# A change to a kernel

A Trainium2 kernel in Tile for eight cores. Each change is traced through the code before it is run; then its result is given, and at the end why.

## The inputs

From the reference program:

~~~python
kernel_name = 'mk_sandwich_d1_jaxref_r8_1535c7'
~~~

The reference program's inputs, by name, type and shape, before any split over the cores:

~~~text
L0_attn_x: bfloat16 [4, 512, 256]
L0_attn_q_project: bfloat16 [2048, 256]
L0_attn_k_project: bfloat16 [512, 256]
L0_attn_v_project: bfloat16 [512, 256]
L0_attn_q_bias: bfloat16 [2048]
L0_attn_k_bias: bfloat16 [512]
L0_attn_v_bias: bfloat16 [512]
L0_attn_o_project: bfloat16 [256, 2048]
L0_attn_ln_weight: bfloat16 [256]
L0_ffn_ln1_w: bfloat16 [256]
L0_ffn_wq: bfloat16 [256, 2048]
L0_ffn_wk: bfloat16 [256, 512]
L0_ffn_wv: bfloat16 [256, 512]
L0_ffn_wo: bfloat16 [2048, 256]
L0_ffn_ln2_w: bfloat16 [256]
L0_ffn_gate_w: bfloat16 [256, 8]
L0_ffn_w1: bfloat16 [8, 256, 1024]
L0_ffn_w2: bfloat16 [8, 1024, 256]
L0_ffn_w3: bfloat16 [8, 256, 1024]
~~~

## The kernel

This version passes the check below. Parts that the changes do not touch are left out, as marked.

~~~python
import numpy as np
import concourse.bass as bass
from concourse import mybir
from concourse.dve_ops import TENSOR_MUL_SAT
from concourse.replica_groups import get_hbm_peer
BF = mybir.dt.bfloat16
FH = mybir.dt.float16
F32 = mybir.dt.float32
I32 = mybir.dt.int32
AF = mybir.ActivationFunctionType
OP = mybir.AluOpType
AX = mybir.AxisListType
ENG = mybir.EngineType
ALL = [list(range(8))]
SHIFT2 = 14.0
R1_MAX = 4.0
def input_shard_spec():
    return {
        "L0_attn_x": (("core_a", "core_b"), None, None),
        "L0_attn_q_project": ("hbm", None),
        "L0_attn_k_project": ("hbm", None),
        "L0_attn_v_project": ("hbm", None),
        "L0_attn_q_bias": ("hbm",),
        "L0_attn_k_bias": ("hbm",),
        "L0_attn_v_bias": ("hbm",),
        "L0_attn_o_project": (None, "hbm"),
        "L0_ffn_wq": (None, "hbm"),
        "L0_ffn_wk": (None, "hbm"),
        "L0_ffn_wv": (None, "hbm"),
        "L0_ffn_wo": ("hbm", None),
    }
def _consts():
    S, D = 512, 128
# ... lines 34 to 50 left out
def _bounds():
    n = (np.arange(4)[None, :] * 128 + np.arange(128)[:, None] + 1).astype(np.float64)
    return (np.exp(80.4) / n).astype(np.float32)
def kernel(tc, ins, outs):
# ... lines 55 to 57 left out
    I = {k.replace("L0_", ""): v for k, v in ins.items()}
    con_d = nc.inline_tensor(_consts(), name="k_consts")
    f32_d = nc.inline_tensor(np.concatenate([np.eye(128, dtype=np.float32), _bounds()], 1), name="k_constf")
    with tc.sbuf_pool(name="wp", bufs=1) as wp, tc.sbuf_pool(name="sp", bufs=1) as sp, \
            tc.sbuf_pool(name="rp", bufs=2) as rp:
        nc.scalar.preload_act_table_set("natural_log_exp_and_others")
        con = wp.tile([128, 2304], FH, name="con")
        constf = wp.tile([128, 132], F32, name="constf")
        vrow = wp.tile([16, 128], BF, name="vrow")
        vb = wp.tile([1, 256], BF, name="vb")
        wrow = wp.tile([128, 256], BF, name="wrow")
        gw = wp.tile([128, 2, 8], BF, name="gw")
        wq = wp.tile([128, 2, 1024], BF, name="wq")
        wk = wp.tile([128, 2, 256], BF, name="wk")
        wv = wp.tile([128, 2, 256], BF, name="wv")
        wo = wp.tile([128, 8, 256], BF, name="wo")
        w1 = wp.tile([128, 8, 2, 1024], BF, name="w1")
        w3 = wp.tile([128, 8, 2, 1024], BF, name="w3")
        w2 = wp.tile([128, 8, 8, 256], BF, name="w2")
        identb = wp.tile([128, 128], BF, name="identb")
        ones1 = wp.tile([1, 128], BF, name="ones1")
        onesf = wp.tile([128, 1], F32, name="onesf")
        epsc = wp.tile([128, 4], F32, name="epsc")
        vecf = wp.tile([128, 16], F32, name="vecf")
        gwf = wp.tile([128, 2, 8], F32, name="gwf")
        cnt = wp.tile([128, 4], F32, name="cnt")
        ident, rotT, maskn = con[:, 0:128], con[:, 128:256], con[:, 256:384]
        cos, sin = con[:, 384:896], con[:, 896:1408]
        tri, ones, iota, keep = con[:, 1408:1536], con[:, 1536:1664], con[:, 1664:2176], con[:, 2176:2304]
        identf = constf[:, 0:128]
        fl2 = lambda t: t[:].rearrange("p t c -> p (t c)")
        vpid = nc.vector.snap(nc.vector.partition_id())
        own = nc.vector.snap((vpid % 2) * 256)
        own1 = nc.vector.snap(vpid % 2)
        own2 = nc.vector.snap((vpid % 2) * 2)
        T, A, V = nc.tensor, nc.scalar, nc.vector
# ... lines 94 to 96 left out
        def stats(mv, src, t):
            st = rp.tile([128, 6], F32, name="st", bufs=4)
            nc.vector.bn_stats(st[:], src)
            nc.vector.bn_aggr(mv[:, t, :], st[:])
        def rsq(dst, src, n, eps_i, scale=1.0):
            lg = rp.tile([128, 4], F32, name="lg")
            nc.scalar.activation(lg[:, :n], src, AF.Ln, bias=epsc[:, eps_i:eps_i + 1], scale=scale)
            nc.scalar.activation(dst, lg[:, :n], AF.Exp, scale=-0.5)
        def center(dst, src, mv, r, t):
            nc.vector.tensor_scalar(dst, src, mv[:, t, 0:1], r[:, t:t + 1], OP.subtract, OP.mult)
        def count_good():
            t1 = rp.tile([128, 32], F32, name="t1", bufs=1)
            t2 = rp.tile([128, 2, 16, 2], F32, name="t2", bufs=1)
            r1 = rin1[:].rearrange("p h a b i -> p (h a b i)")
            r2 = rin2[:].rearrange("p h a b i -> p h (a b) i")
            hi2 = constf[:, 128:132].rearrange("p (h i) -> p h i", h=2).unsqueeze(2).broadcast_to([128, 2, 16, 2])
            nc.vector.tensor_scalar(t1[:], r1, R1_MAX, None, OP.is_le)
            nc.vector.scalar_tensor_tensor(t1[:], r1, 1e-9, t1[:], OP.is_ge, OP.mult, accum_out=cnt[:, 0:1])
            nc.vector.tensor_tensor(t2[:], r2, hi2, OP.is_le)
            t2f, r2f = t2[:].rearrange("p h a i -> p (h a i)"), rin2[:].rearrange("p h a b i -> p (h a b i)")
            nc.vector.scalar_tensor_tensor(t2f, r2f, float(np.exp(-80.0)), t2f, OP.is_ge, OP.mult, accum_out=cnt[:, 1:2])
        rin1 = wp.tile([128, 2, 4, 2, 2], F32, name="rin1")
        rin2 = wp.tile([128, 2, 8, 2, 2], F32, name="rin2")
        def body(exact):
            X = "x" if exact else ""
            x_sb = sp.tile([128, 4, 256], BF, name="x_sb")
            kw = sp.tile([128, 2, 256], BF, name="kw", tag="x1p0")
            vw = sp.tile([128, 2, 256], BF, name="vw", tag="x1p1")
            qw = sp.tile([128, 8, 256], BF, name="qw", tag="O1_1")
            ow = sp.tile([128, 2, 1024], BF, name="ow", tag="OT1_1")
            xr = x[0].rearrange("(t p) c -> p t c", p=128)
            rows = lambda nm: I[nm].rearrange("(n p) c -> p n c", p=128)
            def load_expert(e, after=None):
                for w, nm in ((w1, "ffn_w1"), (w3, "ffn_w3"), (w2, "ffn_w2")):
                    if after is not None:
                        nc.gpsimd.tensor_copy(w[:, e, 0, 0:1], after)
                    nc.sync.dma_start(out=w[:, e], in_=I[nm][e].rearrange("(n p) c -> p n c", p=128))
# ... lines 134 to 141 left out
            nc.sync.dma_start(out=qw[:, 0:4], in_=rows("attn_q_project")[:, 0:4])
            nc.sync.dma_start(out=vw[:], in_=rows("attn_v_project"))
            if not exact:
                nc.sync.dma_start(out=con[:, 384:1408], in_=con_d[:, 384:1408])
            nc.sync.dma_start(out=qw[:, 4:8], in_=rows("attn_q_project")[:, 4:8])
            nc.sync.dma_start(out=ow[:], in_=rows("attn_o_project"))
            if not exact:
                nc.sync.dma_start(out=constf[:], in_=f32_d[:, :])
                nc.sync.dma_start(out=gw[:], in_=rows("ffn_gate_w"))
                nc.sync.dma_start(out=wk[:], in_=rows("ffn_wk"))
                nc.sync.dma_start(out=wv[:], in_=rows("ffn_wv"))
                for k in range(2):
                    for g in range(2):
                        for a in range(2):
                            nc.sync.dma_start(out=wq[:, k].rearrange("p (g m a d) -> p g a m d", g=2, a=2, m=4)[:, g, a],
                                              in_=I["ffn_wq"].rearrange("(k p) (g a m d) -> k p g a m d", k=2, g=2, a=2, m=4)[k, :, g, a])
                nc.sync.dma_start(out=wo[:], in_=rows("ffn_wo"))
                nc.sync.dma_start(out=con[:, 1408:2304], in_=con_d[:, 1408:2304])
                nc.sync.dma_start(out=wrow[:], in_=I["ffn_ln2_w"][:].partition_broadcast(128))
                for e in range(3):
                    load_expert(e)
                nc.vector.memset(ones1[:], 1.0)
                nc.vector.memset(onesf[:], 1.0)
                for i, v in enumerate((1e-5, 1e-5 * 1e-6, 1e-5 * 1e-5, -SHIFT2)):
                    nc.vector.memset(epsc[:, i:i + 1], v)
                nc.vector.tensor_copy(identb[:], ident)
            def out_proj(OTh, wT, dst, ps):
                po = ps.tile([128, 2, 256], F32, name="po", tag="pt")
                for i in range(2):
                    for c in range(8):
                        nc.tensor.matmul(po[:, i, :], lhsT=OTh[:, c, i * 128:(i + 1) * 128], rhs=wT[:, c, :], start=(c == 0), stop=(c == 7))
                nc.scalar.copy(dst[:], po[:])
            def transpose_chunks(O_h, OTh, c0, ps):
                pt = ps.tile([128, 4, 256], FH, name="ptO", tag="pt")
                for c in range(4):
                    for i in range(2):
                        nc.tensor.transpose(pt[:, c, i * 128:(i + 1) * 128], O_h[:, i, (c0 + c) * 128:(c0 + c + 1) * 128], ident)
                nc.vector.tensor_copy(OTh[:, c0:c0 + 4, :], pt[:])
            def run_units(units, hooks):
                for u in units[:2]:
                    u[0]()
                for n, u in enumerate(units):
                    if n + 2 < len(units):
                        units[n + 2][0]()
                    if u[1]:
                        u[1]()
                    for f in hooks.get(n, ()):
                        f()
            class Layer:
                def __init__(s, D, qf, kf, vf, scale, bias, P_dt, O, rin, heads, ps):
                    s.D, s.qf, s.kf, s.vf, s.scale, s.bias, s.P_dt, s.O, s.rin, s.heads, s.ps = D, qf, kf, vf, scale, bias, P_dt, O, rin, heads, ps
                def scores(s, pr, hf, j0, st):
                    pX = s.ps.tile([128, 2, 512], F32, name="pX")
                    P = rp.tile([128, 2, 512], s.P_dt, name=f"P{s.D}", tag="P", bufs=4)
# ... lines 196 to 212 left out
                def weighted(s, pr, hf, st):
                    D = s.D
                    pO = None
                    for a in range(2):
                        if pO is None or D == 128:
                            pO = s.ps.tile([128, 512], F32, name="pO")
                        hh = s.heads(pr)[a]
                        o0 = 0 if D == 128 else a * 2 * (D + 1)
                        for ii in range(2):
                            i = 2 * hf + ii
                            for j in range(i + 1):
                                P = st[j - j % 2]
# ... lines 225 to 231 left out
                def norm(s, pO, hf, pr, aa):
                    D, na = s.D, len(aa)
                    ov = pO[:, 0:na * 2 * (D + 1)].rearrange("p (a b c) -> p a b c", a=na, b=2)
                    ri = s.rin[:, hf, pr, aa[0]:aa[0] + na, :]
                    nc.vector.reciprocal(ri, ov[:, :, :, D])
                    h0, h1 = s.heads(pr)[aa[0]], s.heads(pr)[aa[-1]]
                    dst = s.O[hf][:].rearrange("p i (h d) -> p h i d", d=D)[:, h0:h1 + 1:max(h1 - h0, 1)]
                    nc.vector.tensor_tensor(dst, ov[:, :, :, 0:D], ri.unsqueeze(3).broadcast_to([128, na, 2, D]), OP.mult)
                def units(s):
                    np_ = 512 // s.D
                    us = []
                    for hf in range(2):
                        for pr in range(np_):
                            st = {}
                            if hf:
                                us.append((lambda pr=pr, hf=hf, st=st: s.scores(pr, hf, 0, st), None))
                            us.append((lambda pr=pr, hf=hf, st=st: s.scores(pr, hf, 2 * hf, st), lambda pr=pr, hf=hf, st=st: s.weighted(pr, hf, st)))
                    return us
                def exact(s):
                    D = s.D
                    for pr in range(512 // D):
                        for hh in s.heads(pr):
                            negm = rp.tile([128, 4], BF, name="negm")
                            for i in range(4):
                                pS = s.ps.tile([128, 512], F32, name="pS", tag="pt")
# ... lines 257 to 261 left out
                            for j in range(4):
                                if j % 2 == 0:
                                    Ps.append(rp.tile([128, 2, 512], BF, name="Px", tag="P", bufs=4))
                                pT = s.ps.tile([128, 2, 512], F32, name="pT", tag="pX")
# ... lines 266 to 271 left out
                            for i in range(4):
                                pO = s.ps.tile([128, 512], F32, name="pOx", tag="pO")
                                for j in range(i + 1):
                                    nc.tensor.matmul(pO[:, 0:D + 1], lhsT=Ps[j // 2][:, j % 2, i * 128:(i + 1) * 128], rhs=s.vf(hh, j), start=(j == 0), stop=(j == i))
                                ri = rp.tile([128, 1], F32, name="ri")
                                nc.vector.reciprocal(ri[:], pO[:, D:D + 1])
                                nc.vector.tensor_scalar(s.O[i // 2][:, i % 2, hh * D:(hh + 1) * D], pO[:, 0:D], ri[:], None, OP.mult)
            qT = sp.tile([128, 8, 512], FH, name="qT")
            kT = sp.tile([128, 2, 512], FH, name="kT")
            v1 = sp.tile([128, 4, 2, 129], FH, name="v1")
            oT = wp.tile([128, 8, 256], BF, name="oT")
            qwT = sp.tile([128, 2, 1024], BF, name="qwT", tag="q2")
            kvT = sp.tile([128, 2, 512], BF, name="kvT", tag="k2")
            O1 = [sp.tile([128, 2, 1024], FH, name=f"O1_{i}", tag=f"O1_{i}") for i in range(2)]
            OT1 = [sp.tile([128, 8, 256], FH, name=f"OT1_{i}", tag=f"OT1_{i}") for i in range(2)]
            part = [sp.tile([128, 2, 256], FH, name=f"part_{i}", tag=f"part_{i}") for i in range(2)]
            recv = [sp.tile([128, 2, 256], FH, name=f"recv_{i}") for i in range(2)]
            mv = wp.tile([128, 4, 2], F32, name="mv0")
            r = wp.tile([128, 4], F32, name="r0")
            xn = sp.tile([128, 4, 256], FH, name="xn", tag="av0")
            hT = sp.tile([128, 2, 512], FH, name="hT", tag="av1")
            nc.vector.memset(v1[:, :, :, 128:129], 1.0)
            av = [sp.tile([128, 2, 256], F32, name=f"av{i}", tag=f"av{i}") for i in range(2)]
            x1p = [sp.tile([128, 2, 256], F32, name=f"x1p{i}", tag=f"x1p{i}") for i in range(2)]
            xn2 = [sp.tile([128, 2, 256], FH, name=f"xn2_{i}", tag=f"xn2_{i}") for i in range(2)]
            hT2 = [sp.tile([128, 2, 256], FH, name=f"hT2_{i}") for i in range(2)]
            mva = [wp.tile([128, 2, 2], F32, name=f"mva{i}") for i in range(2)]
            mvb = [wp.tile([128, 2, 2], F32, name=f"mvb{i}") for i in range(2)]
            ra = [wp.tile([128, 2], F32, name=f"ra{i}") for i in range(2)]
            rh = [wp.tile([128, 2], F32, name=f"rh{i}") for i in range(2)]
            q2 = sp.tile([128, 8, 512], FH, name="q2", tag="q2")
            k2 = sp.tile([128, 2, 512], FH, name="k2", tag="k2")
            v2 = sp.tile([128, 4, 4, 65], FH, name="v2")
            O2 = [sp.tile([128, 2, 1024], FH, name=f"O2_{i}", tag=f"O1_{i}") for i in range(2)]
            OT2 = [sp.tile([128, 8, 256], FH, name=f"OT2_{i}", tag=f"OT1_{i}") for i in range(2)]
            part2 = [sp.tile([128, 2, 256], FH, name=f"part2_{i}", tag=f"part_{i}") for i in range(2)]
            recv2 = [sp.tile([128, 256], FH, name=f"recv2_{i}") for i in range(2)]
            h = sp.tile([128, 2, 256], F32, name="h")
            x1o = sp.tile([128, 2, 256], F32, name="x1o")
            nc.vector.memset(v2[:, :, :, 64:65], 1.0)
            def swap(nm, dst, src, src_of, dst_cols):
                if exact:
                    every = sp.tile([128, 8, 512], FH, name="every", tag="qT")
                    with tc.collective(replica_groups=ALL, shared_outs=[every[:]], sems=1, stream=nm + X) as cc:
                        cc.remote_dma_broadcast_einops(every[:], fl2(src), remote_sem=cc.sems[0], repeat="R p f -> S p R f")
                        cc.wait_inc(cc.sems[0], 16, acquire=[every[:]])
                    off = nc.vector.snap((vpid // 2) * 1024 + (1 - vpid % 2) * 512 + (0 if dst_cols == 512 else own))
                    nc.vector.tensor_copy(dst, every[:].rearrange("p r f -> p (r f)")[:, bass.ds(off, dst_cols)])
                    return
                with tc.collective(replica_groups=ALL, shared_outs=[dst], sems=1, stream=nm) as cc:
                    for arm in tc.SwitchCoreId([ENG.Pool], n=128):
                        peer = get_hbm_peer(arm.pa)
                        cc.remote_dma(dst, src_of(arm.logical % 2), remote_sem=cc.sems[0], pid=peer.peer_pid, routing_id=peer.peer_routing_id, dma_engine_mask=peer.peer_dma_mask)
                    cc.wait_inc(cc.sems[0], 16, acquire=[dst])
            def send_pair(hf):
                swap(f"e1{hf}", fl2(recv[hf]), part[hf], lambda p: fl2(part[hf]), 512)
            def send_own(hf):
                swap(f"e2{hf}", recv2[hf][:], part2[hf], lambda p: part2[hf][:, 1 - p, :], 256)
            with tc.psum_pool(name="psB" + X, bufs=2, reuse_waits="tile") as ps:
                def wtrans(src, k, n4, dst, ev):
                    pt = ps.tile([128, 512], BF, name="ptw", tag="pt")
                    for n in range(4):
                        nc.tensor.transpose(pt[:, n * 128:(n + 1) * 128], src(n, k), identb[:])
                    ev(dst, pt[:])
                def norm_x(hf):
                    for t in (2 * hf, 2 * hf + 1):
                        stats(mv, x_sb[:, t, :], t)
                    rsq(r[:, 2 * hf:2 * hf + 2], mv[:, 2 * hf:2 * hf + 2, 1], 2, 1, 1.0 + 1e-6)
                    for t in (2 * hf, 2 * hf + 1):
                        center(xn[:, t, :], x_sb[:, t, :], mv, r, t)
                def trans_x(hf):
                    pt = ps.tile([128, 2, 256], FH, name="pth", tag="pt")
                    for t in range(2):
                        for k in range(2):
                            nc.tensor.transpose(pt[:, k, t * 128:(t + 1) * 128], xn[:, 2 * hf + t, k * 128:(k + 1) * 128], ident)
                    for k in range(2):
                        nc.vector.tensor_scalar(hT[:, k, hf * 256:(hf + 1) * 256], pt[:, k, :], vecf[:, 10 + k:11 + k], None, OP.mult)
                def kv_trans(w, c):
                    pt = ps.tile([128, 2, 256], BF, name="ptk", tag="pt")
                    for k in range(2):
                        for n in range(2):
                            nc.tensor.transpose(pt[:, k, n * 128:(n + 1) * 128], w[:, n, k * 128:(k + 1) * 128], identb[:])
                    nc.scalar.copy(kvT[:, :, c:c + 256], pt[:])
# ... lines 355 to 357 left out
                if not exact:
                    pvr = ps.tile([128, 16], BF, name="pvr", tag="pt")
# ... lines 360 to 364 left out
                def rope_a(n, wT, c0, bcol):
                    pq = ps.tile([128, 2, 512], F32, name="pq", tag="pX")
                    qbs[n] = rp.tile([128, 2, 512], FH, name="qb2", tag="P", bufs=4)
                    for a in range(2):
                        for k in range(2):
                            nc.tensor.matmul(pq[:, a, :], lhsT=wT[:, k, c0 + a * 128:c0 + a * 128 + 128], rhs=hT[:, k, :], start=(k == 0), stop=(k == 1))
                        nc.scalar.activation(qbs[n][:, a, :], pq[:, a, :], AF.Identity, bias=vecf[:, bcol + a:bcol + a + 1])
                def rope_b(n, dst):
                    qb = qbs[n]
                    t1 = rp.tile([128, 2, 512], FH, name="ropet1", tag="ropet1")
                    t2 = rp.tile([128, 2, 512], FH, name="ropet2", tag="ropet2")
                    (nc.gpsimd if n in (1, 3) else nc.vector).tensor_mul(t1[:], qb[:], cos.unsqueeze(1).broadcast_to([128, 2, 512]))
                    for a in range(2):
                        pr = ps.tile([128, 512], F32, name="pr", tag="pO")
                        nc.tensor.matmul(pr[:], lhsT=rotT, rhs=qb[:, a, :], start=True, stop=True)
                        nc.vector.tensor_mul(t2[:, a, :], pr[:], sin)
                    nc.vector.tensor_add(dst, t1[:], t2[:])
                def qtrans(hb, k):
                    wtrans(lambda n, k: qw[:, hb * 4 + n, k * 128:(k + 1) * 128], k, 4, qwT[:, k, hb * 512:(hb + 1) * 512], nc.scalar.copy)
                def v_proj(t):
                    pv = ps.tile([128, 256], F32, name="pv", tag="pt")
                    for k in range(2):
                        nc.tensor.matmul(pv[:], lhsT=hT[:, k, t * 128:(t + 1) * 128], rhs=kvT[:, k, 256:512], start=(k == 0), stop=False)
                    nc.tensor.matmul(pv[:], lhsT=ones1[:], rhs=vb[:], start=False, stop=True)
                    nc.scalar.copy(v1[:, t, :, 0:128], pv[:].rearrange("p (a b) -> p a b", a=2))
                def o_trans(c):
                    pt = ps.tile([128, 512], BF, name="pto", tag="pt")
                    for cc in range(2):
                        for m in range(2):
                            nc.tensor.transpose(pt[:, cc * 256 + m * 128:cc * 256 + (m + 1) * 128], ow[:, m, (2 * c + cc) * 128:(2 * c + cc + 1) * 128], identb[:])
                    nc.scalar.copy(oT[:, 2 * c:2 * c + 2, :], pt[:].rearrange("p (a b) -> p a b", a=2))
# ... lines 396 to 417 left out
                def late_consts():
                    if exact:
                        return
                    pvr = ps.tile([128, 16], BF, name="pvr2", tag="pt")
                    nc.tensor.transpose(pvr[:], vrow[:], identb[0:16, 0:16])
                    nc.vector.tensor_copy(vecf[:, 12:16], pvr[:, 12:16])
                    for k in range(2):
                        nc.vector.tensor_scalar(gwf[:, k, :], gw[:, k, :], vecf[:, 14 + k:15 + k], None, OP.mult)
                def ln_mid(hf):
                    def s1():
                        for t in range(2):
                            nc.vector.tensor_add(av[hf][:, t, :], part[hf][:, t, :], recv[hf][:, t, :])
                            stats(mva[hf], av[hf][:, t, :], t)
                        if not exact:
                            for e in ((3, 4), (5, 6, 7))[hf]:
                                load_expert(e, recv[hf][:, 0, 0:1])
                    def s3():
                        for t in range(2):
                            nc.vector.scalar_tensor_tensor(x1p[hf][:, t, :], av[hf][:, t, :], ra[hf][:, t:t + 1], x_sb[:, 2 * hf + t, :], OP.mult, OP.add)
                            stats(mvb[hf], x1p[hf][:, t, :], t)
                    def s5():
                        for t in range(2):
                            center(xn2[hf][:, t, :], x1p[hf][:, t, :], mvb[hf], rh[hf], t)
                    return [s1, lambda: rsq(ra[hf][:], mva[hf][:, :, 1], 2, 0), s3, lambda: rsq(rh[hf][:], mvb[hf][:, :, 1], 2, 2, 1.0 + 1e-5), s5, lambda: trans_mid(hf)]
                def trans_mid(hf):
                    pt = ps.tile([128, 2, 256], FH, name="pth2", tag="pt")
                    for t in range(2):
                        for k in range(2):
                            nc.tensor.transpose(pt[:, k, t * 128:(t + 1) * 128], xn2[hf][:, t, k * 128:(k + 1) * 128], ident)
                    for k in range(2):
                        nc.vector.tensor_scalar(hT2[hf][:, k, :], pt[:, k, :], vecf[:, 12 + k:13 + k], None, OP.mult)
                def proj2(hf):
                    cs = slice(hf * 256, hf * 256 + 256)
                    def pair(dst, w, ev):
                        pq = ps.tile([128, 2, 256], F32, name="pq2", tag="pt")
                        for m in range(2):
                            for k in range(2):
                                nc.tensor.matmul(pq[:, m, :], lhsT=w(m, k), rhs=hT2[hf][:, k, :], start=(k == 0), stop=(k == 1))
                        ev(dst, pq[:])
                    def v():
                        pv = ps.tile([128, 2, 256], F32, name="pv2", tag="pt")
                        for t in range(2):
                            for k in range(2):
                                nc.tensor.matmul(pv[:, t, :], lhsT=hT2[hf][:, k, t * 128:(t + 1) * 128], rhs=wv[:, k, :], start=(k == 0), stop=(k == 1))
                        nc.scalar.copy(v2[:, 2 * hf:2 * hf + 2, :, 0:64], pv[:].rearrange("p t (a b) -> p t a b", a=4))
                    ps_ = [lambda: pair(k2[:, :, cs], lambda m, k: wk[:, k, m * 128:(m + 1) * 128], nc.vector.tensor_copy), v]
                    for c in (0, 2, 4, 6):
                        ps_.append(lambda c=c: pair(q2[:, c:c + 2, cs], lambda m, k: wq[:, k, (c + m) * 128:(c + m + 1) * 128], nc.vector.tensor_copy if c % 4 else nc.scalar.copy))
                    return ps_
                def own_part(hf):
                    nc.vector.tensor_copy(x1o[:, hf, :], fl2(x1p[hf])[:, bass.ds(own, 256)])
                    sm = wp.tile([128, 8], F32, name=f"sm{hf}")
                    nc.vector.tensor_copy(sm[:, 0:2], fl2(mvb[hf])[:, bass.ds(own2, 2)])
                    nc.vector.tensor_copy(sm[:, 2:4], fl2(mva[hf])[:, bass.ds(own2, 2)])
                    nc.vector.tensor_copy(sm[:, 4:5], ra[hf][:, bass.ds(own1, 1)])
                    rsq(sm[:, 5:6], sm[:, 1:2], 1, 0)
                    nc.vector.tensor_scalar(h[:, hf, :], x1o[:, hf, :], sm[:, 0:1], sm[:, 5:6], OP.subtract, OP.mult)
                    nc.vector.tensor_tensor(sm[:, 2:3], sm[:, 2:3], sm[:, 4:5], OP.mult)
                    nc.vector.tensor_scalar(x1o[:, hf, :], x1o[:, hf, :], sm[:, 2:3], None, OP.subtract)
                tT = sp.tile([128, 2, 2, 128], F32, name="tT", tag="av1")
                tnb = sp.tile([128, 2, 256], BF, name="tnb", tag="xn2_0")
                oc = wp.tile([128, 2, 2, 16], FH, name="oc")
                zz = wp.tile([128, 24], FH, name="zz")
                nc.vector.memset(zz[:], 0.0)
                oh, cum = oc[:, :, :, 0:8], oc[:, :, :, 8:16]
                cw = wp.tile([128, 2, 2], F32, name="cw")
                def gate_a(t):
                    nc.vector.tensor_add(h[:, t, :], h[:, t, :], fl2(part2[t])[:, bass.ds(own, 256)])
                    pt = ps.tile([128, 2, 512], F32, name="ptf", tag="pX")
                    for k in range(2):
                        nc.tensor.matmul(pt[:, k, 0:128], lhsT=h[:, t, k * 128:(k + 1) * 128], rhs=identf, start=True, stop=False, skip_group_check=True)
                    return pt
                def gate_b(t, pt):
                    for k in range(2):
                        nc.tensor.matmul(pt[:, k, 0:128], lhsT=recv2[t][:, k * 128:(k + 1) * 128], rhs=ident, start=False, stop=True, skip_group_check=True)
                    nc.vector.tensor_copy(tT[:, t], pt[:, :, 0:128])
                    pg = ps.tile([128, 8], F32, name="pgt", tag="pt")
                    for k in range(2):
                        nc.tensor.matmul(pg[:], lhsT=tT[:, t, k, :], rhs=gwf[:, k, :], start=(k == 0), stop=(k == 1))
                    nc.vector.tensor_add(h[:, t, :], h[:, t, :], recv2[t][:])
                    sq = rp.tile([128, 256], F32, name="sq", tag="ropet2")
                    ss = rp.tile([128, 1], F32, name="ss")
                    rt = rp.tile([128, 1], F32, name="rt")
                    nc.scalar.activation(sq[:], h[:, t, :], AF.Square, accum_out=ss[:])
                    rsq(rt[:], ss[:], 1, 0, 1.0 / 256)
                    lgt = rp.tile([128, 8], F32, name="lgt")
                    nc.vector.tensor_copy(lgt[:], pg[:])
                    mx = rp.tile([128, 8], F32, name="mx")
                    nc.vector.max(mx[:], lgt[:])
                    ix = rp.tile([128, 8], mybir.dt.uint32, name="ix")
                    nc.vector.max_index(ix[:], mx[:], lgt[:])
                    ixf = rp.tile([128, 2], F32, name="ixf")
                    nc.vector.tensor_copy(ixf[:], ix[:, 0:2])
                    i8 = iota[:, 0:8].unsqueeze(1).broadcast_to([128, 2, 8])
                    xb = ixf[:].unsqueeze(2).broadcast_to([128, 2, 8])
                    nc.vector.tensor_tensor(oc[:, t, :, 0:8], i8, xb, OP.is_equal)
                    nc.vector.tensor_tensor(oc[:, t, :, 8:16], i8, xb, OP.is_gt)
                    nc.vector.scalar_tensor_tensor(tnb[:, t, :], h[:, t, :], rt[:], wrow[:], OP.mult, OP.mult)
                    return mx, rt
                def gate_w(t, mx, rt):
                    ex = rp.tile([128, 4], F32, name="ex")
                    nc.vector.tensor_tensor(ex[:, 0:1], mx[:, 1:2], mx[:, 0:1], OP.subtract)
                    nc.scalar.activation(ex[:, 1:2], ex[:, 0:1], AF.Exp, scale=rt[:])
                    nc.vector.tensor_scalar(ex[:, 2:3], ex[:, 1:2], 1.0, None, OP.add)
                    nc.vector.reciprocal(cw[:, t, 0:1], ex[:, 2:3])
                    nc.vector.tensor_tensor(cw[:, t, 1:2], ex[:, 1:2], cw[:, t, 0:1], OP.mult)
                def gate0():
                    gate_w(0, *gate_b(0, gate_a(0)))
# ... lines 526 to 550 left out
                else:
# ... lines 552 to 575 left out
                    def out_last(cc):
                        if po2[0] is None:
                            po2[0] = ps.tile([128, 2, 512], F32, name="po2", tag="pX")
                        for i in range(2):
                            for c in cc:
                                nc.tensor.matmul(po2[0][:, i, 0:256], lhsT=OT2[1][:, c, i * 128:(i + 1) * 128], rhs=wo[:, c, :], start=(c == 0), stop=(c == 7))
                            if 7 in cc:
                                (nc.scalar.copy if i else nc.vector.tensor_copy)(part2[1][:, i, :], po2[0][:, i, 0:256])
                    def tr_last(cc):
                        pt = ps.tile([128, 2, 256], FH, name="ptO2", tag="pt")
                        for n, c in enumerate(cc):
                            for i in range(2):
                                nc.tensor.transpose(pt[:, n, i * 128:(i + 1) * 128], O2[1][:, i, c * 128:(c + 1) * 128], ident)
                        nc.vector.tensor_copy(OT2[1][:, cc[0]:cc[1] + 1:cc[1] - cc[0], :], pt[:])
# ... lines 590 to 597 left out
                pc = ps.tile([128, 2, 512], F32, name="pc", tag="pX")
                pn, rank, offs = pc[0:1, 1, 0:16], pc[:, 0, 0:16], pc[:, 0, 16:24]
                def add(dst, lhsT, rhs, stop=False):
                    for k in range(2):
                        nc.tensor.matmul(dst, lhsT=lhsT, rhs=rhs[:, k], start=False, stop=stop and k == 1, skip_group_check=True)
# ... lines 603 to 612 left out
                ji = wp.tile([1, 16], I32, name="ji")
                msk = wp.tile([128, 2, 8], F32, name="msk")
                rk = wp.tile([128, 2, 8], F32, name="rk")
                offb = wp.tile([128, 8], F32, name="offb")
# ... lines 617 to 621 left out
            Sw = sp.tile([128, 2, 512], FH, name="Sw", tag="Sw")
            ScT = sp.tile([128, 4, 256], FH, name="ScT", tag="kT")
            yT = sp.tile([128, 2, 768], BF, name="yT", tag="OT1_1")
            y = sp.tile([128, 4, 256], BF, name="y", tag="O1_0")
            gt2 = sp.tile([128, 2, 8, 256], BF, name="gt2", tag="q2")
            pos = wp.tile([128, 2, 2], F32, name="pos")
            with tc.psum_pool(name="psC" + X, bufs=2, reuse_waits="tile") as ps:
                pds = [ps.tile([128, 2, 256], F32, name="pd", bufs=1)] * 2
                Ss, xgs = {}, {}
                def select(e):
                    Ss[e] = rp.tile([128, 2, 256], BF, name="S", tag="ropet1")
                    for t in range(2):
                        nc.vector.tensor_scalar(Ss[e][:, t, :], iota[:, 1:257], rk[:, t, e:e + 1], None, OP.is_equal)
                def gather(e):
                    f = (lambda ap, reg: ap.shape_from_register(reg)) if e else (lambda ap, reg: ap)
                    px = ps.tile([128, 2, 256], F32, name="px", tag="pm", bufs=1)
                    for k in range(2):
                        for t in range(2):
                            nc.tensor.matmul(f(px[:, k, :], sT[e]), lhsT=tnb[:, t, k * 128:(k + 1) * 128],
                                             rhs=f(Ss[e][:, t, :], sT[e]), start=(t == 0), stop=(t == 1))
                    xgs[e] = rp.tile([128, 2, 256], BF, name="xg", tag="qb", bufs=3)
                    nc.scalar.activation(f(xgs[e][:], sA[e][0]), f(px[:], sA[e][0]), AF.Copy)
# ... lines 644 to 647 left out
                def shapes(es):
                    for i in range(0, len(es), 2):
                        T.move_shape([sT[e] for e in es[i:i + 2]], [[(1, num[e])] for e in es[i:i + 2]])
                        for eng, s in ((A, sA), (V, sV)):
                            eng.move_shape([q for e in es[i:i + 2] for q in s[e]], [[(1, num[e]), (w, 2)] for e in es[i:i + 2] for w in (256, 264)])
# ... lines 653 to 657 left out
                gl = wp.tile([128, 2, 8], F32, name="gl")
                nc.vector.scalar_tensor_tensor(gl[:], rk[:], -1.0, offb[:].unsqueeze(1).broadcast_to([128, 2, 8]), OP.add, OP.add)
                op = wp.tile([128, 2, 2, 8], F32, name="op")
                nc.vector.tensor_tensor(op[:], oc[:, :, :, 0:8], gl[:].unsqueeze(2).broadcast_to([128, 2, 2, 8]), OP.mult)
                nc.vector.tensor_reduce(pos[:], op[:], AX.X, OP.add)
                for t in range(2):
                    s2 = rp.tile([128, 512], FH, name="s2", tag="ropet2")
                    nc.gpsimd.tensor_scalar(Sw[:, t, :], iota, pos[:, t, 0:1], cw[:, t, 0:1], OP.is_equal, OP.mult)
                    nc.gpsimd.tensor_scalar(s2[:], iota, pos[:, t, 1:2], cw[:, t, 1:2], OP.is_equal, OP.mult)
                    nc.gpsimd.tensor_add(Sw[:, t, :], Sw[:, t, :], s2[:])
                def up(e, f2):
                    pu = ps.tile([128, 2, 256], F32, name="pu", bufs=3)
                    pg = ps.tile([128, 2, 256], F32, name="pg", bufs=3)
                    for w, p in ((w1, pu), (w3, pg)):
                        for fi in range(2):
                            f = 2 * f2 + fi
                            for k in range(2):
                                nc.tensor.matmul(p[:, fi, :].shape_from_register(sT[e]), lhsT=w[:, e, k, f * 128:(f + 1) * 128],
                                                 rhs=xgs[e][:, k, :].shape_from_register(sT[e]), start=(k == 0), stop=(k == 1))
                    ru_ = rp.tile([128, 2, 264], BF, name="ru_", tag="P", bufs=4)
                    rv = ru_[:, :, 0:256]
                    nc.scalar.activation(rv.shape_from_register(sA[e][1]), pu[:].shape_from_register(sA[e][0]), AF.Relu)
                    nc.vector.custom_op(TENSOR_MUL_SAT, out=gt2[:, e % 2, 2 * f2:2 * f2 + 2, :].shape_from_register(sV[e][0]),
                                        in0=pg[:].shape_from_register(sV[e][0]), in1=rv.shape_from_register(sV[e][1]), s0=3e38, s1=-3e38)
                off = []
                def down(e):
                    pd = pds[e % 2]
                    for c in range(2):
                        for f in range(8):
                            nc.tensor.matmul(pd[:, c, :].shape_from_register(sT[e]), lhsT=w2[:, e, f, c * 128:(c + 1) * 128],
                                             rhs=gt2[:, e % 2, f, :].shape_from_register(sT[e]), start=(f == 0), stop=(f == 7))
                    nc.scalar.copy(yT[:, :, bass.ds(off[e], 256)], pd[:])
                for e in range(9):
                    if e == 4 and not exact:
                        count_good()
                    for f2 in range(4):
                        if e < 8:
                            up(e, f2)
                        if f2 == 0 and e < 6:
# ... lines 697 to 701 left out
                        if f2 == 2 and e == 0:
                            off.extend(nc.values_load_multi_w_load_instructions(ji[0:1, 0:8], (ENG.Activation,), min_val=0, max_val=512,
                                                                                skip_runtime_bounds_check_because="a count over 512 rows")[1])
                        if f2 == 1 and e:
                            down(e - 1)
                    if e in (5, 7):
                        t = (e - 5) // 2
                        pt = ps.tile([128, 4, 128], FH, name="pts", tag="pm", bufs=1)
                        for b in range(4):
                            nc.tensor.transpose(pt[:, b, :], Sw[:, t, b * 128:(b + 1) * 128], ident)
                        nc.vector.tensor_copy(ScT[:, :, t * 128:(t + 1) * 128], pt[:])
                py = ps.tile([128, 4, 256], BF, name="py", tag="pm", bufs=1)
                for b in range(4):
                    for c in range(2):
                        nc.tensor.transpose(py[:, b, c * 128:(c + 1) * 128], yT[:, c, b * 128:(b + 1) * 128], identb[:])
                    if b % 2:
                        (nc.scalar.copy if b == 1 else nc.vector.tensor_copy)(y[:, b - 1:b + 1, :], py[:, b - 1:b + 1, :])
                pos_ = [ps.tile([128, 256], F32, name="pof", tag="pu", bufs=3) for t in range(2)]
                for t in range(2):
                    for b in range(4):
                        nc.tensor.matmul(pos_[t][:], lhsT=ScT[:, b, t * 128:(t + 1) * 128], rhs=y[:, b, :], start=(b == 0), stop=(b == 3))
                mvy = rp.tile([128, 2, 2], F32, name="mvy")
                ry = rp.tile([128, 2], F32, name="ry")
                fins = []
                ov = out.rearrange("b (t h p) c -> t h p b c", h=2, t=2, p=128)
                for t in range(2):
                    yo = sp.tile([128, 256 + 2 * t], BF, name=f"yo{t}")
                    fin = sp.tile([128, 8, 256 + 2 * t], BF, name=f"fin{t}", tag=("qT", "O1_1")[t])
                    fins.append(fin)
                    nc.vector.tensor_add(h[:, t, :], h[:, t, :], pos_[t][:])
                    stats(mvy, h[:, t, :], t)
                    rsq(ry[:, t:t + 1], mvy[:, t, 1:2], 1, 0)
                    center(h[:, t, :], h[:, t, :], mvy, ry, t)
                    nc.vector.tensor_add(yo[:, 0:256], h[:, t, :], x1o[:, t, :])
                    if t:
                        nc.vector.tensor_add(yo[:, 256:257], cnt[:, 0:1], cnt[:, 1:2])
                        nc.vector.memset(yo[:, 257:258], 0.0)
                    with tc.collective(replica_groups=ALL, shared_outs=[fin[:]], sems=1, stream=f"e3{t}" + X) as cc:
                        cc.remote_dma_broadcast_einops(fin[:], yo[:], remote_sem=cc.sems[0], repeat="R p f -> S p R f")
                        cc.wait_inc(cc.sems[0], 16, acquire=[fin[:]])
                    for hh in range(2):
                        (nc.sync, nc.scalar)[hh].dma_start(out=ov[t, hh], in_=fin[:].rearrange("p (b h) c -> h p b c", h=2)[hh, :, :, 0:256])
                if exact:
                    return
                g8 = rp.tile([128, 8], F32, name="g8")
                gsum = rp.tile([128, 1], F32, name="gsum")
                nc.vector.tensor_scalar(g8[:], fins[1][:, :, 256], 96.0, 0.0, OP.is_equal, OP.add, accum_out=gsum[:])
                pgood = ps.tile([1, 1], F32, name="pgood", tag="pm", bufs=1)
                nc.tensor.matmul(pgood[:], lhsT=gsum[:], rhs=onesf[:], start=True, stop=True)
                fl = wp.tile([1, 1], I32, name="fl")
                nc.vector.tensor_scalar(fl[:], pgood[:], 1023.5, None, OP.is_lt)
            return fl
        fl = body(False)
        flv = nc.values_load(fl[0:1, 0:1], min_val=0, max_val=1, skip_runtime_bounds_check_because="the result of a comparison")
        with tc.If(flv != 0, preferred_fallthrough_block=False):
            body(True)
~~~

## The check

Each version is built for the chip and then run in the instruction-level simulator with its race detector on. The run must end, and the outputs must be finite and agree with the reference within bounds. A version can fail by a data race, a semaphore race, a deadlock, NaN or inf, wrong values, a read of memory that it has not written, or a refusal by the build. The simulator fills memory that was never written with NaN and refuses most reads of bytes that still belong to an earlier tile. Tile gives a tile its slot at its first write; tiles of one tag take their slots in the order in which the code first writes them, while other ready work may be reordered; a deadlock over slots is found when the kernel is built.

## Change 1, to the kernel above

~~~diff
--- before.py
+++ after.py
@@ -2,6 +2,8 @@
 import concourse.bass as bass
 from concourse import mybir
 from concourse.dve_ops import TENSOR_MUL_SAT
+from concourse.kernels.custom_comms.operand import get_peer_info
+from concourse.libnrt import PhysicalAddress, logical_to_physical_core_id
 from concourse.replica_groups import get_hbm_peer
 BF = mybir.dt.bfloat16
 FH = mybir.dt.float16
@@ -77,10 +79,11 @@
         identb = wp.tile([128, 128], BF, name="identb")
         ones1 = wp.tile([1, 128], BF, name="ones1")
         onesf = wp.tile([128, 1], F32, name="onesf")
-        epsc = wp.tile([128, 4], F32, name="epsc")
+        epsc = wp.tile([128, 6], F32, name="epsc")
         vecf = wp.tile([128, 16], F32, name="vecf")
         gwf = wp.tile([128, 2, 8], F32, name="gwf")
         cnt = wp.tile([128, 4], F32, name="cnt")
+        gcnt = wp.tile([128, 8, 2], BF, name="gcnt")
         ident, rotT, maskn = con[:, 0:128], con[:, 128:256], con[:, 256:384]
         cos, sin = con[:, 384:896], con[:, 896:1408]
         tri, ones, iota, keep = con[:, 1408:1536], con[:, 1536:1664], con[:, 1664:2176], con[:, 2176:2304]
@@ -102,6 +105,11 @@
             lg = rp.tile([128, 4], F32, name="lg")
             nc.scalar.activation(lg[:, :n], src, AF.Ln, bias=epsc[:, eps_i:eps_i + 1], scale=scale)
             nc.scalar.activation(dst, lg[:, :n], AF.Exp, scale=-0.5)
+        def rpow(dst, src, eps, scale=1.0):
+            n = src.shape[-1]
+            tm = rp.tile([128, 4], F32, name="lg")
+            nc.gpsimd.tensor_scalar(tm[:, :n], src, scale, eps, OP.mult, OP.add)
+            nc.gpsimd.tensor_tensor(dst, tm[:, :n], epsc[:, 4:4 + n], OP.pow)
         def center(dst, src, mv, r, t):
             nc.vector.tensor_scalar(dst, src, mv[:, t, 0:1], r[:, t:t + 1], OP.subtract, OP.mult)
         def count_good():
@@ -164,6 +172,7 @@
                 nc.vector.memset(onesf[:], 1.0)
                 for i, v in enumerate((1e-5, 1e-5 * 1e-6, 1e-5 * 1e-5, -SHIFT2)):
                     nc.vector.memset(epsc[:, i:i + 1], v)
+                nc.vector.memset(epsc[:, 4:6], -0.5)
                 nc.vector.tensor_copy(identb[:], ident)
             def out_proj(OTh, wT, dst, ps):
                 po = ps.tile([128, 2, 256], F32, name="po", tag="pt")
@@ -438,7 +447,7 @@
                     def s5():
                         for t in range(2):
                             center(xn2[hf][:, t, :], x1p[hf][:, t, :], mvb[hf], rh[hf], t)
-                    return [s1, lambda: rsq(ra[hf][:], mva[hf][:, :, 1], 2, 0), s3, lambda: rsq(rh[hf][:], mvb[hf][:, :, 1], 2, 2, 1.0 + 1e-5), s5, lambda: trans_mid(hf)]
+                    return [s1, lambda: rpow(ra[hf][:], mva[hf][:, :, 1], 1e-5), s3, lambda: rpow(rh[hf][:], mvb[hf][:, :, 1], 1e-10, 1.0 + 1e-5), s5, lambda: trans_mid(hf)]
                 def trans_mid(hf):
                     pt = ps.tile([128, 2, 256], FH, name="pth2", tag="pt")
                     for t in range(2):
@@ -470,7 +479,7 @@
                     nc.vector.tensor_copy(sm[:, 0:2], fl2(mvb[hf])[:, bass.ds(own2, 2)])
                     nc.vector.tensor_copy(sm[:, 2:4], fl2(mva[hf])[:, bass.ds(own2, 2)])
                     nc.vector.tensor_copy(sm[:, 4:5], ra[hf][:, bass.ds(own1, 1)])
-                    rsq(sm[:, 5:6], sm[:, 1:2], 1, 0)
+                    rpow(sm[:, 5:6], sm[:, 1:2], 1e-5)
                     nc.vector.tensor_scalar(h[:, hf, :], x1o[:, hf, :], sm[:, 0:1], sm[:, 5:6], OP.subtract, OP.mult)
                     nc.vector.tensor_tensor(sm[:, 2:3], sm[:, 2:3], sm[:, 4:5], OP.mult)
                     nc.vector.tensor_scalar(x1o[:, hf, :], x1o[:, hf, :], sm[:, 2:3], None, OP.subtract)
@@ -498,8 +507,8 @@
                     sq = rp.tile([128, 256], F32, name="sq", tag="ropet2")
                     ss = rp.tile([128, 1], F32, name="ss")
                     rt = rp.tile([128, 1], F32, name="rt")
-                    nc.scalar.activation(sq[:], h[:, t, :], AF.Square, accum_out=ss[:])
-                    rsq(rt[:], ss[:], 1, 0, 1.0 / 256)
+                    nc.scalar.activation(sq[:], h[:, t, :], AF.Square, scale=1.0 / 16, accum_out=ss[:])
+                    rpow(rt[:], ss[:], 1e-5)
                     lgt = rp.tile([128, 8], F32, name="lgt")
                     nc.vector.tensor_copy(lgt[:], pg[:])
                     mx = rp.tile([128, 8], F32, name="mx")
@@ -686,10 +695,40 @@
                         for f in range(8):
                             nc.tensor.matmul(pd[:, c, :].shape_from_register(sT[e]), lhsT=w2[:, e, f, c * 128:(c + 1) * 128],
                                              rhs=gt2[:, e % 2, f, :].shape_from_register(sT[e]), start=(f == 0), stop=(f == 7))
-                    nc.scalar.copy(yT[:, :, bass.ds(off[e], 256)], pd[:])
+                        if e == 7:
+                            nc.scalar.copy(yT[:, c, bass.ds(off[e], 256)], pd[:, c, :])
+                    if e < 7:
+                        nc.scalar.copy(yT[:, :, bass.ds(off[e], 256)], pd[:])
+                def back(b0, tag, ev):
+                    py = ps.tile([128, 2, 256], BF, name="py", tag=tag, bufs=3)
+                    for b in range(2):
+                        for c in range(2):
+                            nc.tensor.transpose(py[:, b, c * 128:(c + 1) * 128], yT[:, c, (b0 + b) * 128:(b0 + b + 1) * 128], identb[:])
+                    ev(py)
+                def ev01(py):
+                    nc.scalar.copy(y[:, 0:2, :], py[:])
+                def ev23(py):
+                    nc.vector.tensor_copy(y[:, 2, :], py[:, 0, :])
+                    nc.scalar.copy(y[:, 3, :], py[:, 1, :])
+                def scatter(t, b0):
+                    for b in (b0, b0 + 1):
+                        nc.tensor.matmul(pos_[t][:], lhsT=ScT[:, b, t * 128:(t + 1) * 128], rhs=y[:, b, :], start=False, stop=(b == 3))
+                def scatter_h(t):
+                    pos_.append(ps.tile([128, 256], F32, name="pof", tag="pu", bufs=3))
+                    nc.tensor.matmul(pos_[t][:], lhsT=identf, rhs=h[:, t, :], start=True, stop=False)
+                    scatter(t, 0)
+                def share_counts():
+                    cs = wp.tile([128, 2], BF, name="cs")
+                    nc.vector.tensor_add(cs[:, 0:1], cnt[:, 0:1], cnt[:, 1:2])
+                    nc.vector.memset(cs[:, 1:2], 0.0)
+                    with tc.collective(replica_groups=ALL, shared_outs=[gcnt[:]], sems=1, stream="e4") as cc:
+                        cc.remote_dma_broadcast_einops(gcnt[:], cs[:], remote_sem=cc.sems[0], repeat="R p f -> S p R f")
+                        cc.wait_inc(cc.sems[0], 16, acquire=[gcnt[:]])
+                pos_ = []
                 for e in range(9):
                     if e == 4 and not exact:
                         count_good()
+                        share_counts()
                     for f2 in range(4):
                         if e < 8:
                             up(e, f2)
@@ -704,48 +743,43 @@
                                                                                 skip_runtime_bounds_check_because="a count over 512 rows")[1])
                         if f2 == 1 and e:
                             down(e - 1)
-                    if e in (5, 7):
-                        t = (e - 5) // 2
+                    if e == 7:
+                        back(0, "pg", ev01)
+                    if e in (5, 6):
+                        t = e - 5
                         pt = ps.tile([128, 4, 128], FH, name="pts", tag="pm", bufs=1)
                         for b in range(4):
                             nc.tensor.transpose(pt[:, b, :], Sw[:, t, b * 128:(b + 1) * 128], ident)
                         nc.vector.tensor_copy(ScT[:, :, t * 128:(t + 1) * 128], pt[:])
-                py = ps.tile([128, 4, 256], BF, name="py", tag="pm", bufs=1)
-                for b in range(4):
-                    for c in range(2):
-                        nc.tensor.transpose(py[:, b, c * 128:(c + 1) * 128], yT[:, c, b * 128:(b + 1) * 128], identb[:])
-                    if b % 2:
-                        (nc.scalar.copy if b == 1 else nc.vector.tensor_copy)(y[:, b - 1:b + 1, :], py[:, b - 1:b + 1, :])
-                pos_ = [ps.tile([128, 256], F32, name="pof", tag="pu", bufs=3) for t in range(2)]
-                for t in range(2):
-                    for b in range(4):
-                        nc.tensor.matmul(pos_[t][:], lhsT=ScT[:, b, t * 128:(t + 1) * 128], rhs=y[:, b, :], start=(b == 0), stop=(b == 3))
+                scatter_h(0)
+                back(2, "pg", ev23)
+                scatter_h(1)
                 mvy = rp.tile([128, 2, 2], F32, name="mvy")
                 ry = rp.tile([128, 2], F32, name="ry")
-                fins = []
                 ov = out.rearrange("b (t h p) c -> t h p b c", h=2, t=2, p=128)
                 for t in range(2):
-                    yo = sp.tile([128, 256 + 2 * t], BF, name=f"yo{t}")
-                    fin = sp.tile([128, 8, 256 + 2 * t], BF, name=f"fin{t}", tag=("qT", "O1_1")[t])
-                    fins.append(fin)
-                    nc.vector.tensor_add(h[:, t, :], h[:, t, :], pos_[t][:])
-                    stats(mvy, h[:, t, :], t)
-                    rsq(ry[:, t:t + 1], mvy[:, t, 1:2], 1, 0)
-                    center(h[:, t, :], h[:, t, :], mvy, ry, t)
-                    nc.vector.tensor_add(yo[:, 0:256], h[:, t, :], x1o[:, t, :])
-                    if t:
-                        nc.vector.tensor_add(yo[:, 256:257], cnt[:, 0:1], cnt[:, 1:2])
-                        nc.vector.memset(yo[:, 257:258], 0.0)
+                    yo = sp.tile([128, 256], BF, name=f"yo{t}")
+                    fin = sp.tile([128, 8, 256], BF, name=f"fin{t}", tag=("qT", "O1_1")[t])
+                    scatter(t, 2)
+                    stats(mvy, pos_[t][:], t)
+                    rpow(ry[:, t:t + 1], mvy[:, t, 1:2], 1e-5)
+                    nc.vector.tensor_scalar(h[:, t, :], pos_[t][:], mvy[:, t, 0:1], None, OP.subtract)
+                    nc.vector.scalar_tensor_tensor(yo[:], h[:, t, :], ry[:, t:t + 1], x1o[:, t, :], OP.mult, OP.add)
                     with tc.collective(replica_groups=ALL, shared_outs=[fin[:]], sems=1, stream=f"e3{t}" + X) as cc:
-                        cc.remote_dma_broadcast_einops(fin[:], yo[:], remote_sem=cc.sems[0], repeat="R p f -> S p R f")
-                        cc.wait_inc(cc.sems[0], 16, acquire=[fin[:]])
+                        for arm in tc.SwitchCoreId([ENG.Pool], n=128):
+                            chip, rank = arm.logical - arm.logical % 8, arm.logical % 8
+                            at = lambda q: PhysicalAddress.from_phys(logical_to_physical_core_id(chip + q, arm.node_id_4, trn_type="TRN2"), node_id=arm.node_id_4)
+                            to = get_peer_info(arm.pa, at(0))
+                            cc.remote_dma(fin[:, rank, :], yo[:], remote_sem=cc.sems[0], pid=to.peer_pid, routing_id=to.peer_routing_id, dma_engine_mask=to.peer_dma_mask)
+                            if rank == 0:
+                                cc.wait_inc(cc.sems[0], sum(get_peer_info(at(q), at(0)).peer_dma_mask.bit_count() for q in range(8)), acquire=[fin[:]])
                     for hh in range(2):
-                        (nc.sync, nc.scalar)[hh].dma_start(out=ov[t, hh], in_=fin[:].rearrange("p (b h) c -> h p b c", h=2)[hh, :, :, 0:256])
+                        (nc.sync, nc.scalar)[hh].dma_start(out=ov[t, hh], in_=fin[:].rearrange("p (b h) c -> h p b c", h=2)[hh])
                 if exact:
                     return
                 g8 = rp.tile([128, 8], F32, name="g8")
                 gsum = rp.tile([128, 1], F32, name="gsum")
-                nc.vector.tensor_scalar(g8[:], fins[1][:, :, 256], 96.0, 0.0, OP.is_equal, OP.add, accum_out=gsum[:])
+                nc.vector.tensor_scalar(g8[:], gcnt[:, :, 0], 96.0, 0.0, OP.is_equal, OP.add, accum_out=gsum[:])
                 pgood = ps.tile([1, 1], F32, name="pgood", tag="pm", bufs=1)
                 nc.tensor.matmul(pgood[:], lhsT=gsum[:], rhs=onesf[:], start=True, stop=True)
                 fl = wp.tile([1, 1], I32, name="fl")
~~~

### Trace

1. The diff, hunk by hunk.
 - Imports: `get_peer_info`, `PhysicalAddress`, `logical_to_physical_core_id`.
 - `epsc` grows to [128, 6]; new `gcnt` [128, 8, 2] BF in `wp`.
 - New `rpow` on GpSimd, through tag `lg` and `epsc[:, 4:4 + n]`; a memset of `epsc[:, 4:6]` to -0.5.
 - `rpow` replaces `rsq` in `ln_mid`, `own_part`, `gate_b` and the tail; the Square takes scale 1/16.
 - `down(7)` evacuates `pd` per `c`; `back`, `scatter`, `scatter_h` and `share_counts` are new; tags `pg` and `pu` are reused for `py` and `pof`.
 - `share_counts` runs at e == 4 with stream `e4`, filling `gcnt`.
 - `back(0)` runs at e == 7; `ScT` is built at e == 5 and 6.
 - The tail: `h` enters `pos_` by an identity matmul; `fin` is [128, 8, 256]; the broadcast becomes one `remote_dma` per core to `at(0)`, with a wait only where `rank == 0`.
 - `g8` reads `gcnt[:, :, 0]`.

2. `rpow`. Operands are `mva[hf][:, :, 1]`, `mvb`, `sm`, `ss`, `mvy`: all SBUF tiles, so GpSimd never meets PSUM. n is 2, 2, 1, 1, 1, so `epsc[:, 4:4 + n]` stays within 6 columns. The memset of 4:6 comes before any use; the exact body inherits it, because `epsc` lies outside `body`. Epsilons: index 0 was 1e-5; index 2 was 1e-5 * 1e-5 = 1e-10. Both agree. The two Pool instructions of `rpow` work on the same partitions, so each Q7 core reads what it wrote itself. Whether the builder takes `OP.pow` on this engine: the Trainium skill does not say; no printed line refuses it.

3. The Square. (h/16)^2 summed over 256 columns is sum(h^2)/256; the old form applied 1/256 inside the Ln. The results are equal.

4. PSUM of `psC`. `pd` 1 bank, `pm` 1, `pu` 3, `pg` 3: 8 banks. The new `py` is 2*256*2 = 1024 bytes and `pof` 1024 bytes, each in one bank. No growth. `py` at e == 7 follows the four `pg` tiles of `up(7, ·)`, whose readers are already written in the code, so a slot frees. `down(7)` comes afterwards and waits on no PSUM slot that `back(0)` holds.

5. Does `back(0)` read rows of `yT` that are not final? It runs after `down(6)` (e == 7, f2 == 1). A core owns 256 tokens with two choices each: 512 entries. `off[7]` is 512 minus the count of expert 7, and that count is at most 256 as a token picks an expert once; so `off[7]` >= 256. Rows 0 to 255 are complete before expert 7, and `down(7)` writes columns 256 and up. The suspicion closes on that bound. `back(2)` follows `down(7)` and reads 256 to 511; the largest write ends at 512 + 256 = 768, the width of `yT`.

6. `down(7)`: `nc.scalar.copy(yT[:, c, ...], pd[:, c, :])` between the two halves. ScalarE reads half 0 while TensorE wants half 1 in the same bank; Tile orders same-bank accesses of two engines. The start at c == 1 clears written bits of the whole bank, which the PSUM page of the Trainium skill says leaves data alone; half 0 is already summed. Correct values.

7. The `pos_` groups. `scatter_h(0)`: start=True with `identf` and `h`, then b = 0, 1 with start=False. `back(2)` transposes go to a `pg` bank. `scatter_h(1)` opens another `pu` bank. `scatter(0, 2)` closes with b == 3. Two groups are open in two different banks, so neither start clears the other. The fp32 product followed by 16-bit ones also occurs in `gate_a` and `gate_b`, there with `skip_group_check`; here each bank has only one group, so the omission shows no conflict. `h[:, t]` is overwritten only after the matmul that reads it, a dependency Tile tracks.

8. `ev23`: VectorE reads `py[:, 0]`, ScalarE `py[:, 1]` of one bank; Tile serializes them. `ScT` at e == 5 and 6 alternates on `pm` with `gather`; each tile has its reader before the next. `ScT` is complete before `scatter_h`.

9. `share_counts`. `cnt[:, 0:1] + cnt[:, 1:2]` is 32 + 64 = 96, exact in bf16. All eight cores broadcast into `gcnt`, wait for 16 and acquire it, so the `gcnt` that `g8` reads has a writer on each core. `cs` column 1 is memset. The flag is the same on all cores.

10. The new last collective, per core. Sender: `cc.remote_dma(fin[:, rank, :], yo[:], ... pid=to.peer_pid ...)` with `to` towards `at(0)`. Core 3 writes slice 3 of core 0's `fin`; core 0 writes slice 0. Wait on core 0: the sum over q of the bit counts of `get_peer_info(at(q), at(0)).peer_dma_mask`, the same masks the senders use. The sum matches if an increment comes per mask bit, as in the wait of 16 for the pair exchange; slices 0 to 7 are then all present. `at` is called in its own arm, so late binding does no harm. The remaining API behaviour is not printed.

11. Who writes `fin` on cores 1 to 7? Formerly `remote_dma_broadcast_einops(fin[:], yo[:], ..., repeat="R p f -> S p R f")` filled all eight rows on every core, and each core did `cc.wait_inc(cc.sems[0], 16, acquire=[fin[:]])`. Now every destination is `at(0)`, and the acquire is under `if rank == 0`. On core 5, no local instruction and no remote write touches its `fin`.

12. Is `fin` read there? `(nc.sync, nc.scalar)[hh].dma_start(out=ov[t, hh], in_=fin[:].rearrange(...)[hh])` stands outside the switch, after the collective, with no rank test. So cores 1 to 7 each issue four DMAs over the whole of their `fin`. The listing of `fin` in `shared_outs` puts no data in them.

13. What do those bytes hold? `fin0` takes tag `qT`, which held `qT`; `fin1` takes `O1_1`, which held `qw`, `O1_1`, `O2_1`. On cores 1 to 7 the bytes still carry those tiles' contents. The simulator refuses most reads of bytes that still belong to an earlier tile. Two escapes remain unseen: that `shared_outs` alone hands the bytes to `fin`, and that only core 0's `out` is compared. The first would still leave stale or NaN data in the other cores' `out`; only both together would let the version pass.

14. Weighing. Steps 2 to 9 close on bounds, slots or Tile's ordering. The fault is steps 11 to 13: certain on every schedule, at the first output DMA of t = 0 on cores 1 to 7, which read `fin` without any write. The forecast is a refused read of unwritten memory or an earlier tile's bytes; next would come wrong values or NaN on those cores. The doubt is how `shared_outs` is counted and which cores' outputs are compared.

Verdict before the run: it reads memory that it has not written, or goes out of bounds (chance of passing: 36 in 100).

### Result

The version read memory that it had not written, or went out of bounds.

~~~text
concourse.bass_interp.WorkerFailure: Worker process crashed during simulation: 2 (exit code 1), 3 (exit code 1), 4 (exit code 1), 5 (exit code 1), 6 (exit code 1), 7 (exit code 1), 8 (exit code 1)
Worker 2 raised RuntimeError: Attempt to read data for sbuf tensor fin0_2860 (id: 245) accessed memory that's potentially conflicting with
- qT_181 (line 288, id: 34)
(The other workers' errors are in this exception's `raised`, and on stderr.)
~~~

## Trying a fix

Steps 11 to 13 found it. Workers 2 to 8 are the cores of rank 1 to 7; `fin0_2860` is their never-written `fin0`, and `qT_181` still owns the bytes of tag `qT`. Each printed `out` DMA needs a filled `fin`, so every core must be sent the rows.

~~~diff
--- before.py
+++ after.py
@@ -767,11 +767,6 @@
                     nc.vector.scalar_tensor_tensor(yo[:], h[:, t, :], ry[:, t:t + 1], x1o[:, t, :], OP.mult, OP.add)
                     with tc.collective(replica_groups=ALL, shared_outs=[fin[:]], sems=1, stream=f"e3{t}" + X) as cc:
-                        for arm in tc.SwitchCoreId([ENG.Pool], n=128):
-                            chip, rank = arm.logical - arm.logical % 8, arm.logical % 8
-                            at = lambda q: PhysicalAddress.from_phys(logical_to_physical_core_id(chip + q, arm.node_id_4, trn_type="TRN2"), node_id=arm.node_id_4)
-                            to = get_peer_info(arm.pa, at(0))
-                            cc.remote_dma(fin[:, rank, :], yo[:], remote_sem=cc.sems[0], pid=to.peer_pid, routing_id=to.peer_routing_id, dma_engine_mask=to.peer_dma_mask)
-                            if rank == 0:
-                                cc.wait_inc(cc.sems[0], sum(get_peer_info(at(q), at(0)).peer_dma_mask.bit_count() for q in range(8)), acquire=[fin[:]])
+                        cc.remote_dma_broadcast_einops(fin[:], yo[:], remote_sem=cc.sems[0], repeat="R p f -> S p R f")
+                        cc.wait_inc(cc.sems[0], 16, acquire=[fin[:]])
                     for hh in range(2):
                         (nc.sync, nc.scalar)[hh].dma_start(out=ov[t, hh], in_=fin[:].rearrange("p (b h) c -> h p b c", h=2)[hh])
~~~

Each of the eight senders adds 2 to every receiver's semaphore, so the wait of 16 covers all eight slices of `fin` on every core, and the output DMAs wait through `acquire`. The shapes match: `yo` is [128, 256], `fin` [128, 8, 256]. The early count exchange `e4` and the shorter tail stay. What remains is a fault hidden behind the crash, such as wrong values from the new `pos_` groups or a race in `e4`. Chance of passing: 87 in 100.

The patched version passed the check.

The run confirms the cause and cures the fault: each core again receives the rows that its output DMAs read. It was not run on a chip. Given up is the send to one core; `e4`, `rpow`, `back` and `scatter` stay, none tested alone. The try's "every core must be sent the rows" is too strong: limiting the output DMAs to rank 0 was another place to mend, if no other `out` is needed.

## Why change 1 failed

The rule that decides it is the checker's: most reads of bytes that still belong to an earlier tile are refused, and this output DMA's read is one of them. A write on one core does nothing for the tile of the same name on another. `shared_outs` names the buffer; it puts no data in it.

Before the change `remote_dma_broadcast_einops` pushed into `fin` on all eight cores, and each core's wait of 16 held the output DMAs back through `acquire=[fin[:]]`. Those DMAs needed no rank test then.

On a chip the read itself does not fault. Cores 1 to 7 would store stale bytes to their `out`; whether anyone uses that `out` is not printed, so harm is unclear.

The trace in hindsight. The forecast was right, and steps 11 to 13 decided it.

Step 10 let the wait count rest on unprinted API behaviour; the patched version no longer contains that wait. Step 2 left `OP.pow` on GpSimd open; the patched version passed with it, so the checker accepts it.

Of step 13's two escapes, the result rules out the first: `shared_outs` does not hand the bytes to `fin` on a core that receives nothing. The patched version, which fills `fin` on all eight cores, does not test the second, that the comparison reads core 0's `out` alone.

To carry over. When a broadcast becomes a send to one core, list every later read of the receive buffer on each other core and find its local or remote writer there; a rank test on the wait does not guard an output DMA that stands outside it.
